# A change to a kernel

A Trainium2 kernel in raw Bass. Each change is traced through the code before it is run; then its result is given, and at the end why.

## The inputs

From the reference program:

~~~python
kernel_name = 'mk_recurrent_d1_jaxref_r4_1ce301'
~~~

The reference program's inputs, by name, type and shape:

~~~text
L0_attn_x: float32 [2, 2048, 256]
L0_attn_W_qkv: float32 [768, 256]
L0_attn_W_proj: float32 [256, 256]
L0_attn_b_proj: float32 [256]
L0_attn_ln_gamma: float32 [256]
L0_attn_ln_beta: float32 [256]
L0_attn_spatial_centers: float32 [256, 2]
L0_ffn_wqkv: float32 [2, 256, 1536]
L0_ffn_q_scale: float32 [2, 64]
L0_ffn_k_scale: float32 [2, 64]
L0_ffn_wo: float32 [2, 512, 256]
L0_ffn_ln_g: float32 [2, 256]
L0_ffn_ln_b: float32 [2, 256]
L0_ffn_w1: float32 [2, 256, 1364]
L0_ffn_b1: float32 [2, 1364]
L0_ffn_w2: float32 [2, 682, 256]
L0_ffn_b2: float32 [2, 256]
~~~

## The kernel

This version passes the check below. Parts that the changes do not touch are left out, as marked.

~~~python
from contextlib import ExitStack
import numpy as np
import concourse.bass as bass
from concourse import mybir
P = 128
F32 = mybir.dt.float32
BF16 = mybir.dt.bfloat16
ALU = mybir.AluOpType
ACT = mybir.ActivationFunctionType
AX = mybir.AxisListType
RMAX = bass.bass_isa.ReduceOp.max
BANK = 512
B, N, D = 2, 2048, 256
T = B * N
HEADS, HD = 16, 16
# ... lines 16 to 18 left out
CHUNK = 512
NCHUNK = T // CHUNK
JT = CHUNK // P
NMB = 2 * D // P
QC = N // CHUNK
KB = N // P
STEPS = B * QC * KB
GROUPS = B * QC
# ... lines 27 to 31 left out
LEAD = KB + 5
MSTEP = 13
PRING = 16
SRING = 3
ST_USES = STEPS + GROUPS
PAIRS = STEPS // 2
PV_USES = KB // 4 * 2
PVH = GROUPS * PV_USES
VW = 32
LAYERS = 2
WINDOW = 128
NWIN = N // WINDOW
LH, LD = 8, 64
INNER = LH * LD
PAIR = P // LD
NPAIR = LH // PAIR
# ... lines 48 to 53 left out
ITEMS = LAYERS * B
# ... lines 55 to 58 left out
HALF = CHUNK // 2
SUMS_STEP = 6
FIRST_STEP = 9
def build(nc, x, wqkT, wvT, wpT, b_proj, gamma, beta, centers, centersT, wqkv, qk_gain, qk_gain_swapped, rotary,
          wo, ln_gain, ln_bias, w1, b1, w2, b2, out):
    xT_dram = nc.dram_tensor("xT_scratch", (2, P, T), F32, kind="Internal").ap()
    q_dram = nc.dram_tensor("q_parts", (HEADS, PARTS * HD, T), BF16, kind="Internal").ap()
    k_dram = nc.dram_tensor("k_parts", (HEADS, PARTS * HD, T), BF16, kind="Internal").ap()
    res_dram = nc.dram_tensor("res_scratch", (T, D), F32, kind="Internal").ap()
    acc_dram = nc.dram_tensor("acc_scratch", (B, HEADS, P, N), F32, kind="Internal").ap()
    with ExitStack() as top:
        def sem(name):
            return top.enter_context(nc.semaphore(name))
# ... lines 72 to 76 left out
        wqkv_sb = keep("wqkv_sb", [P, LAYERS, 2, 3 * INNER], F32)
        w1_sb = keep("w1_sb", [P, LAYERS, 2, 2 * HB * HP], F32)
        w2_sb = keep("w2_sb", [HP, LAYERS, HB, D], F32)
        wp_sb = keep("wp_sb", [P, 2, D], F32)
        b1_sb = keep("b1_sb", [HP, LAYERS, 2 * HB], F32)
        b2_sb = keep("b2_sb", [P, LAYERS, 2], F32)
        lng_sb = keep("lng_sb", [P, LAYERS, 2], F32)
        lnb_sb = keep("lnb_sb", [P, LAYERS, 2], F32)
        gains = keep("gains", [P, LAYERS, 4, LD], F32)
# ... lines 86 to 104 left out
        xnT = phase1.enter_context(nc.sbuf_tensor("xnT", [P, 2, 2, CHUNK], F32))
# ... lines 106 to 110 left out
        rest = phase1.enter_context(nc.sbuf_tensor("rest", [P, NMB, CHUNK], F32))
        parts = phase1.enter_context(nc.sbuf_tensor("parts", [P, NMB, PARTS, CHUNK], BF16))
        phase1.close()
        q_aug = sb("q_aug", [P, B, N], BF16)
        k_aug = sb("k_aug", [P, B, N], BF16)
        v_cur = sb("v_cur", [P, B, KB, VW], F32)
        probs = sb("probs", [P, PRING, CHUNK], F32)
        acc_sb = sb("acc_sb", [P, CHUNK], F32)
        pair_max = sb("pair_max", [P, QC, 2], F32)
        row_max = sb("row_max", [P, QC], F32)
        shift = sb("shift", [P, QC, SHIFT_ROWS], BF16)
# ... lines 122 to 125 left out
        tables = fb("tables", [P, 4, LD])
        tab = fb("tab", [P, LAYERS, 4, LD])
# ... lines 128 to 131 left out
        xT = fb("xT", [P, LAYERS, B, 2, 1 + WINDOW])
        x1T = fb("x1T", [P, LAYERS, B, 2, 1 + WINDOW])
        kT = fb("kT", [P, LAYERS, B, NPAIR, 2 * WINDOW])
        vw = fb("vw", [P, LAYERS, B, 2, INNER])
# ... lines 136 to 161 left out
        wo_sb = fb("wo_sb", [P, LAYERS, NPAIR, D])
# ... lines 163 to 193 left out
        aug_loaded = [sem(f"aug_loaded{b}") for b in range(B)]
        v_copied = sem("v_copied")
        st_ready = sem("st_ready")
        smax_ready = sem("smax_ready")
        smax_read = sem("smax_read")
        max_step = sem("max_step")
        shift_ready = sem("shift_ready")
        shift_saved = sem("shift_saved")
        prob_ready = sem("prob_ready")
        bias_done = sem("bias_done")
        pv_done = sem("pv_done")
        acc_saved = sem("acc_saved")
        acc_stored = sem("acc_stored")
        phase1_end = sem("phase1_end")
# ... lines 208 to 213 stand in the diff
        final_in = [sem(f"final_in{b}") for b in range(B)]
        qk_ready = sem("qk_ready")
        v_ready = sem("v_ready")
        squares_done = sem("squares_done")
        norm_sums = sem("norm_sums")
        inv_norms = sem("inv_norms")
        q_crossed = sem("q_crossed")
        k_crossed = sem("k_crossed")
        k_added = sem("k_added")
        q_turned = sem("q_turned")
        k_turned = sem("k_turned")
        qT_done = sem("qT_done")
# ... lines 226 to 276 left out
        def parts_of(k):
            return (k // B) % LAYERS, k % B
# ... lines 279 to 286 left out
            return range(first, first + LH // 2)
        def is_final(k):
            return k % ITEMS >= ITEMS - B
        def final_of(i, k):
            return i * B + k % B
        def items(engine):
            yield 0, 0, True
            with engine.Fori(0, NWIN - 1) as i:
                for k in range(1, ITEMS + 1):
                    yield i, k, True
            for k in range(1, ITEMS):
                yield NWIN - 1, k, k < ITEMS - 1
# ... lines 299 to 310 stand in the diff
            sp.dma_start(wv_sb[:], wvT.rearrange("(k p) e -> p k e", p=P)).then_inc(consts_in, 16)
            sp.dma_start(gamma_sb[:], gamma.partition_broadcast(P)).then_inc(consts_in, 16)
            sp.dma_start(beta_sb[:], beta.partition_broadcast(P)).then_inc(consts_in, 16)
            sp.dma_start(bproj_sb[:], b_proj.partition_broadcast(P)).then_inc(consts_in, 16)
            sp.dma_start(crow[:], centersT.partition_broadcast(P)).then_inc(dist_in, 16)
            sp.dma_start(ccol[1:P, 0, :], centers[0:P - 1, :]).then_inc(dist_in, 16)
            sp.dma_start(ccol[0:1, 0, :], centers[0:1, :]).then_inc(dist_in, 16)
            sp.dma_start(ccol[:, 1, :], centers[P - 1:2 * P - 1, :]).then_inc(dist_in, 16)
            sp.dma_start(ccol[:, 2, :], centers[PTS - 1, :].partition_broadcast(P)).then_inc(dist_in, 16)
            xv = x.rearrange("b (c j p) d -> (b c) p j d", p=P, j=JT)
            def load(c, half):
                sp.dma_start(x_in[:, half], xv[c]).then_inc(x_loaded[half], 16)
            load(0, 0)
            load(1, 1)
            for u in range(2):
                nc.sync.sem_inc(xT_stored[u], 16)
            for mb in range(NMB):
                nc.sync.sem_inc(parts_stored[mb], 16 * PARTS)
            nc.sync.sem_inc(res_stored, 16)
            with nc.sync.Fori(0, NCHUNK // 2) as it:
                for u in range(2):
                    c = it * 2 + u
                    after_next = nc.sync.snap((c + 2) % NCHUNK)
                    token = nc.sync.snap(c * CHUNK)
                    sp.wait_ge(xn_ready, c + 1)
                    sp.dma_start(x_in[:, u], xv[bass.ds(after_next, 1)][0]).then_inc(x_loaded[u], 16)
                    sp.wait_ge(part3, c * NMB + 1)
                    sp.wait_ge(xnT_ready, c + 2)
                    sp.dma_start(xT_dram[:, :, bass.ds(token, CHUNK)].rearrange("k p t -> p k t"),
                                 xnT[:, u]).then_inc(xT_stored[u], 16)
                    for mb in range(NMB):
# ... lines 342 to 344 left out
                        dst = (q_dram if mb < 2 else k_dram)[heads:heads + P // HD, :, bass.ds(token, CHUNK)]
# ... lines 346 to 349 left out
                    sp.dma_start(res_dram[bass.ds(token, CHUNK), :].rearrange("(j p) d -> p j d", p=P),
# ... lines 351 to 358 left out
            nc.sync.sem_inc(phase1_end, 1)
            sp.wait_ge(phase1_end, 5)
            def load_aug(h, b):
                for dram, aug, first, single in ((q_dram, q_aug, 0, 0), (k_dram, k_aug, 1, 2)):
                    src = dram[bass.ds(h, 1), :, b * N:(b + 1) * N][0]
                    for row, part, n in ((0, first, 2), (2, single, 1), (3, 0, 3)):
                        sp.dma_start(aug[row * HD:(row + n) * HD, b, :],
                                     src[part * HD:(part + n) * HD]).then_inc(aug_loaded[b], 16)
            load_aug(0, 0)
            sp.dma_start(wqkv_sb[:], wqkv.rearrange("l (k p) e -> p l k e", p=P)).then_inc(ff_weights, 16)
            sp.dma_start(w1_sb[:], w1.rearrange("l (k p) e -> p l k e", p=P)).then_inc(ff_weights, 16)
            sp.dma_start(w2_sb[:], w2.rearrange("l (j p) e -> p l j e", p=HP)).then_inc(ff_weights, 16)
            sp.dma_start(wp_sb[:], wpT.rearrange("(k p) e -> p k e", p=P)).then_inc(ff_weights, 16)
            sp.dma_start(b1_sb[:], b1).then_inc(ff_weights, 16)
            sp.dma_start(b2_sb[:], b2).then_inc(ff_weights, 16)
            sp.dma_start(lng_sb[:], ln_gain).then_inc(ff_weights, 16)
            sp.dma_start(lnb_sb[:], ln_bias).then_inc(ff_weights, 16)
            for k, src in ((0, qk_gain), (1, qk_gain_swapped)):
                for l in range(LAYERS):
                    sp.dma_start(gains[:, l, k::2, :], src[l].partition_broadcast(P)).then_inc(ff_weights, 16)
# ... lines 379 to 407 stand in the diff
                    src = src.rearrange("h (g s d) t -> h g s d t", g=4, s=2)
                    for s_ in range(2):
                        for g in range(4):
                            sp.dma_start(heads_win[:, b, s_, f, g, :], src[:, g, s_]).then_inc(heads_in[b], 16)
            def load_finals(i):
                for b in range(B):
                    sp.wait_ge(result_stored[b], i * 16 + 16)
                    sp.dma_start(x_win[:, b], x[b, bass.ds(i * WINDOW, WINDOW), :]).then_inc(final_in[b], 16)
                    sp.dma_start(res_win[:, b], res_dram[bass.ds(i * WINDOW + b * N, WINDOW), :]).then_inc(final_in[b], 16)
            def store(i, b):
# ... lines 418 to 426 stand in the diff
                after = nc.sync.snap(i + 1)
                later = nc.sync.snap((i + 2) % NWIN)
                load_finals(i)
                for b in range(B):
                    sp.wait_ge(x_carried, at(i, b) + ITEMS)
                    load_window(after, b)
                for b in range(B):
                    sp.wait_ge(heads_ready, i * B + (b + 1))
                    load_heads(after, b)
                    if b == B - 1:
                        sp.wait_ge(tab_ready, i * LAYERS + 2 * LAYERS)
                        sp.dma_start(tables[:], rotary[bass.ds(later, 1)][0]).then_inc(tables_in, 16)
# ... lines 439 to 442 left out
            for b in range(B):
                sp.wait_ge(result_stored[b], 16 * (NWIN + 1))
                sp.wait_ge(final_in[b], 32 * NWIN)
                sp.wait_ge(x_window[b], 16 * NWIN)
                sp.wait_ge(heads_in[b], 16 * 16 * NWIN)
            sp.wait_ge(tables_in, 16 * (NWIN + 1))
        @block.gpsimd
        def _(pool):
# ... lines 451 to 458 left out
            with nc.gpsimd.Fori(0, NCHUNK) as c:
# ... lines 460 to 465 left out
                nc.gpsimd.tensor_tensor(xn2[:], xn2[:], gamma_sb[:].unsqueeze(1).to_broadcast([P, JT, D]),
                                        ALU.mult).then_inc(res_step, 1)
# ... lines 468 to 470 left out
            nc.gpsimd.sem_inc(phase1_end, 1)
# ... lines 472 to 476 left out
            pool.wait_ge(v_saved, NCHUNK + 1)
            pool.wait_ge(bias_ready, 1)
            with nc.gpsimd.Fori(0, HEADS) as h:
                pool.wait_ge(pv_done, h * PVH + 1)
                for b in range(B):
                    nc.gpsimd.tensor_copy(v_cur[:, b, :, 0:HD],
                                          v_all[:, b * KB:(b + 1) * KB, bass.ds(h * HD, HD)]).then_inc(v_copied, 1)
                    for kb in range(3):
                        step = b * QC * KB + kb
                        pool.wait_ge(prob_ready, h * STEPS + (step + 2))
                        rows = P if kb < 2 else 1
# ... lines 488 to 497 stand in the diff
            nc.gpsimd.memset(half_power[:], -0.5).then_inc(ff_const, 1)
            nc.gpsimd.memset(one[:], 1.0).then_inc(ff_const, 1)
# ... lines 500 to 523 stand in the diff
                pool.wait_ge(norm_sums, at(i, k, 4 - n, 4))
                nc.gpsimd.tensor_tensor(norm, norm, half_power[:], ALU.pow).then_inc(inv_norms, 1)
            def carry_keys(i, k):
                l, b = parts_of(k)
                pool.wait_ge(scores_done, at(i, k, 2, 2))
                move(kT[:, l, b, :, 0:WINDOW], kT[:, l, b, :, WINDOW:]).then_inc(k_carried, 1)
            def widen_sums(i, k):
                b = k % B
                pool.wait_ge(inv_rows, at(i, k))
                nc.gpsimd.tensor_tensor(oT[:, b].rearrange("p j (r d) -> p (j r) d", d=LD),
                                        row_sums[:, b].unsqueeze(2).to_broadcast([P, LH, LD]),
                                        one[:].unsqueeze(1).to_broadcast([P, LH, LD]), ALU.mult).then_inc(widened, 1)
# ... lines 536 to 540 left out
            def carry_inputs(i, k):
                l, b = parts_of(k)
                pool.wait_ge(x1_ready, at(i, k))
                move(xT[:, l, b, :, 0:1], xT[:, l, b, :, WINDOW:]).then_inc(x_carried, 1)
            def carry_values(i, k):
                l, b = parts_of(k)
                pool.wait_ge(o_done, at(i, k))
                move(vw[:, l, b, 0], vw[:, l, b, 1]).then_inc(v_carried, 1)
# ... lines 549 to 552 left out
            def next_table(i, k):
                pool.wait_ge(k_crossed, at(i, k + 1))
                pool.wait_ge(tables_in, i * 16 + (16 * (k // ITEMS) + 32))
                rotary_table(k // B % LAYERS)
# ... lines 557 to 564 left out
                nc.gpsimd.tensor_tensor(parts4[:, :, 0], parts4[:, :, 0], parts4[:, :, 1], ALU.add
                                        ).then_inc(heads_added, 1)
            def gate_branch(i, k):
                b, f = k % B, final_of(i, k)
                pool.wait_ge(tanh_done, f + 1)
                nc.gpsimd.tensor_tensor(silu[:, b], silu[:, b], one[:].to_broadcast([P, D]), ALU.add
                                        ).then_inc(result_step, 1)
                pool.wait_ge(y_kept, f + (1 + B))
                pool.wait_ge(result_step, f * 3 + 1)
                nc.gpsimd.tensor_tensor(silu[:, b], silu[:, b], y_tok[:, b], ALU.mult).then_inc(result_step, 1)
                pool.wait_ge(sum_ready, f + (1 + B))
                pool.wait_ge(result_step, f * 3 + 2)
# ... lines 577 to 585 stand in the diff
            for i, k, more in items(nc.gpsimd):
                widen_sums(i, k)
                if more:
                    invert_norms(i, k + 1, 1)
                invert_deviation(i, k)
                carry_inputs(i, k)
                if more:
                    invert_norms(i, k + 1, 0)
                if not is_final(k):
                    add_heads(i, k)
                carry_hidden(i, k)
                carry_values(i, k)
# ... lines 598 to 608 left out
        def _(act):
            act.wait_ge(dist_step, 5)
            nc.scalar.activation(dist[:], dist[:], ACT.Sqrt).then_inc(dist_sqrt, 1)
            nc.scalar.sem_inc(xnT_ready, 1)
            nc.scalar.sem_inc(v_saved, 1)
# ... lines 614 to 621 left out
            with nc.scalar.Fori(0, NCHUNK // 2) as it:
                for u in range(2):
# ... lines 624 to 637 left out
                    nc.scalar.copy(v_all[:, bass.ds(it * (2 * JT) + u * JT, JT), :],
                                   banks[:, 6:8, :].rearrange("p a (j d) -> p (a j) d", d=D)).then_inc(v_saved, 1)
            act.wait_ge(v_saved, NCHUNK + 1)
            nc.scalar.sem_inc(phase1_end, 1)
            act.wait_ge(phase1_end, 5)
            act.wait_ge(dist_scale, 1)
            nc.scalar.activation(bias_exp[:], dist[:], ACT.Exp, scale=dmax[:, 4:5]).then_inc(dist_exp, 1)
            def save_shift(group, use):
                b, qc = (group // QC) % B, group % QC
                nc.scalar.copy(q_aug[TERM_ROWS:AUG, b, qc * CHUNK:(qc + 1) * CHUNK],
                               banks[TERM_ROWS:AUG, use % SRING, 0:CHUNK // 2].bitcast(BF16)).then_inc(shift_saved, 1)
            def save_sums(h, group):
                act.wait_ge(pv_done, h * PVH + ((group + 1) * PV_USES + 1))
                act.wait_ge(acc_stored, (h * GROUPS + group) * 16 + 16)
                nc.scalar.copy(acc_sb[:], banks[:, 3, :]).then_inc(acc_saved, 1)
            nc.scalar.sem_inc(prob_ready, 1)
# ... lines 654 to 678 stand in the diff
                b = k % B
                act.wait_ge(qk_ready, at(i, k, n + 1, 2))
                nc.scalar.activation(squares[:, b, n], banks[:, lanes(b) + n, :], ACT.Square).then_inc(squares_done, 1)
            def keep_v(i, k):
                l, b = parts_of(k)
                act.wait_ge(v_ready, at(i, k))
                act.wait_ge(v_carried, at(i, k))
                nc.scalar.copy(vw[:, l, b, 1], banks[:, lanes(b) + 2, :]).then_inc(v_kept, 1)
            def keep_q(i, k):
                b = k % B
                act.wait_ge(qT_done, at(i, k))
                nc.scalar.copy(qT[:, b], banks[:, lanes(b) + 3, :]).then_inc(qT_kept, 1)
            def keep_k(i, k):
# ... lines 692 to 694 left out
                nc.scalar.copy(kT[:, l, b, :, WINDOW:],
# ... lines 696 to 765 left out
        def _(dve):
            dve.wait_ge(dist_in, 16 * 5)
            for kb in range(3):
                nc.vector.tensor_scalar(dist[:, kb, :], crow[:, 0, :], ccol[:, kb, 0:1], None, ALU.subtract)
                last = nc.vector.tensor_scalar(dtmp[:, kb, :], crow[:, 1, :], ccol[:, kb, 1:2], None, ALU.subtract)
            last.then_inc(dist_step, 1)
            dve.wait_ge(dist_step, 1)
            nc.vector.tensor_tensor(dist[:], dist[:], dist[:], ALU.mult).then_inc(dist_step, 1)
            nc.vector.tensor_tensor(dtmp[:], dtmp[:], dtmp[:], ALU.mult).then_inc(dist_step, 1)
# ... lines 775 to 780 left out
            nc.vector.tensor_scalar(dmax[:, 3:4], dmax[:, 1:2], DIST_MIN, -BIAS_STRENGTH, ALU.is_gt,
                                    ALU.mult).then_inc(dist_step, 1)
# ... lines 783 to 785 left out
            nc.vector.tensor_tensor(dmax[:, 4:5], dmax[:, 5:6], dmax[:, 3:4], ALU.mult).then_inc(dist_scale, 1)
            def layer_norm(c, n, src, dst, done):
# ... lines 788 to 795 left out
                nc.vector.tensor_tensor(between[:], between[:], between[:], ALU.mult)
                nc.vector.tensor_scalar(mv[:, n, :, 0], total[:, :, 0], 0.5, None, ALU.mult).then_inc(ln_dve[n], 1)
                dve.wait_ge(ln_dve[n], c * 5 + (3))
                nc.vector.scalar_tensor_tensor(between[:], between[:], D / 4.0, total[:, :, 1], ALU.mult,
                                               ALU.add).then_inc(ln_dve[n], 1)
                dve.wait_ge(ln_dve[n], c * 5 + (4))
                nc.vector.tensor_scalar(mv[:, n, :, 1], between[:], 1.0 / D, LN_EPS, ALU.mult, ALU.add
# ... lines 803 to 806 left out
                for j in range(JT):
                    last = nc.vector.tensor_scalar(dst[:, j, :], src[:, j, :], mv[:, n, j, 0:1], rstd[:, n, j:j + 1],
                                                   ALU.subtract, ALU.mult)
                last.then_inc(done, 1)
            nc.vector.sem_inc(rest_ready, NMB)
# ... lines 812 to 815 left out
            with nc.vector.Fori(0, NCHUNK // 2) as it:
# ... lines 817 to 830 left out
            nc.vector.sem_inc(phase1_end, 1)
# ... lines 832 to 837 left out
            def max_pair(before, t):
                q, half = (t // 2) % QC, t % 2
                dve.wait_ge(smax_ready, before + (t + 1))
                nc.vector.tensor_reduce(pair_max[:, q, half:half + 1], banks[:, 4 + 2 * (t % 2):6 + 2 * (t % 2), :],
                                        AX.XY, ALU.max).then_inc(smax_read, 1)
            def split_max(before, group):
                dve.wait_ge(smax_read, before * (PAIRS // GROUPS) + (group + 1) * (PAIRS // GROUPS) + 2)
                if group > 0:
                    dve.wait_ge(shift_saved, before + group)
                nc.vector.tensor_tensor(row_max[:], pair_max[:, :, 0], pair_max[:, :, 1], ALU.max).then_inc(max_step, 1)
                dve.wait_ge(max_step, before * 2 + (2 * group + 1))
                nc.vector.tensor_copy(shift[:, :, 0], row_max[:]).then_inc(max_step, 1)
                dve.wait_ge(max_step, before * 2 + (2 * group + 2))
                nc.vector.tensor_tensor(shift[:, :, 1], row_max[:], shift[:, :, 0], ALU.subtract).then_inc(shift_ready, 1)
            nc.vector.sem_inc(smax_read, 2)
            for t in range(PAIRS // GROUPS):
                max_pair(0, t)
# ... lines 855 to 872 stand in the diff
            H2 = LD // 2
            def cross(i, k, n, crossed_done):
                l, b = parts_of(k)
                if n == 0:
                    dve.wait_ge(tab_ready, i * LAYERS + (LAYERS * (k // ITEMS) + l + 1))
                dve.wait_ge(qk_ready, at(i, k, n + 1, 2))
                qk = banks[:, lanes(b) + n, :].rearrange("p (h d) -> p h d", d=LD)
                cos, sin = tab[:, l, 2 * n, :], tab[:, l, 2 * n + 1, :]
                cr = crossed[:, b, n].rearrange("p (h d) -> p h d", d=LD)
                nc.vector.tensor_tensor(turned[:, b, n].rearrange("p (h d) -> p h d", d=LD), qk,
                                        cos.unsqueeze(1).to_broadcast([P, LH, LD]), ALU.mult)
                for half in range(2):
                    o = slice(half * H2, (half + 1) * H2)
                    s_ = slice((1 - half) * H2, (2 - half) * H2)
                    last = nc.vector.tensor_tensor(cr[:, :, o], qk[:, :, s_],
                                                   sin[:, o].unsqueeze(1).to_broadcast([P, LH, H2]), ALU.mult)
# ... lines 889 to 893 left out
            def turn_k(i, k):
# ... lines 895 to 900 left out
                nc.vector.tensor_tensor(t8, t8, norms[:, b, LH:].unsqueeze(2).to_broadcast([P, LH, LD]),
                                        ALU.mult).then_inc(k_turned, 1)
# ... lines 903 to 908 left out
            def bound_norms(i, k, n):
# ... lines 910 to 912 left out
                nc.vector.tensor_scalar(norm, norm, NORM_MIN * NORM_MIN, 1.0 if n else QK_SCALE ** -2, ALU.max,
                                        ALU.mult).then_inc(norm_sums, 1)
            def largest(i, k, n):
# ... lines 916 to 920 left out
                nc.vector.sem_inc(scores_seen, 1)
# ... lines 922 to 931 left out
            def scale_o(i, k):
# ... lines 933 to 935 left out
                nc.vector.tensor_tensor(oT[:, b], banks[:, lanes(b), :].rearrange("p (j t) -> p j t", t=WINDOW),
                                        oT[:, b], ALU.mult).then_inc(o_kept, 1)
            def add_attention(i, k):
# ... lines 939 to 941 left out
                nc.vector.tensor_tensor(x1T[:, l, b, :, 1:], banks[:, lanes(b) + 1, 0:D]
                                        .rearrange("p (f t) -> p f t", t=WINDOW), xT[:, l, b, :, 1:],
                                        ALU.add).then_inc(x1_ready, 1)
            def normalise(i, k):
# ... lines 946 to 950 left out
                nc.vector.sem_inc(stats_seen, 1)
# ... lines 952 to 955 left out
                nc.vector.tensor_scalar(hn[:, b], h_tok, fmv[:, b, 0:1], fmv[:, b, 1:2],
                                        ALU.subtract, ALU.mult).then_inc(hn_ready, 1)
            def gate(i, k, part):
# ... lines 959 to 961 left out
                for j in range(4 * part, min(4 * part + 4, HB)):
                    last = nc.vector.scalar_tensor_tensor(
                        uT[:, b, j], banks[0:HP, lanes(b) + 2 + j // 4, (j % 4) * P:(j % 4 + 1) * P],
                        b1_sb[:, l, j:j + 1], gated[:, b, j], ALU.add, ALU.mult)
                last.then_inc(u_ready, 1)
            def add_hidden(i, k):
                l, b = parts_of(k)
                dve.wait_ge(w2_done, at(i, k))
                if l < LAYERS - 1:
                    dve.wait_ge(x_carried, at(i, k + B))
                    dst = xT[:, l + 1, b, :, 1:]
# ... lines 973 to 984 left out
            def scale_heads(i, k):
# ... lines 986 to 988 left out
                nc.vector.tensor_tensor(heads_T[:, b], heads_win[:, b, 0, :, 0, :], heads_win[:, b, 1, :, 0, :],
                                        ALU.mult).then_inc(heads_ready, 1)
# ... lines 991 to 1035 left out
        def _(pe):
            pe.wait_ge(pool_const, 2)
            pe.wait_ge(consts_in, 16 * NCONST)
            nc.tensor.sem_inc(xT_done, 1)
            nc.tensor.sem_inc(v_done, 1)
# ... lines 1041 to 1048 left out
            with nc.tensor.Fori(0, NCHUNK // 2) as it:
# ... lines 1050 to 1068 left out
            nc.tensor.sem_inc(phase1_end, 1)
            pe.wait_ge(phase1_end, 5)
            pe.wait_ge(dve_const, 1)
            def max_tile(before, t):
                pair, b, q, kq = t // 2, (t // (QC * KB)) % B, (t // (N // BANK)) % KB, t % (N // BANK)
                if t % 2 == 0:
                    pe.wait_ge(smax_read, before + (pair + 1))
                for m in range(0, P, CT):
                    last = nc.tensor.matmul(banks[m:m + CT, 4 + t % 4, :],
                                            q_aug[0:TERM_ROWS, b, q * P + m:q * P + m + CT],
                                            k_aug[0:TERM_ROWS, b, kq * BANK:(kq + 1) * BANK], start=True, stop=True)
                if t % 2 == 1:
                    last.then_inc(smax_ready, 1)
            def bank_free(h, first_step, use):
                first_use = use_of(first_step)
                if use < first_use + SRING:
                    pe.wait_ge(prob_ready, h * STEPS + (first_step + 1))
                    return
                group, kb = divmod(use - SRING, KB + 1)
                if kb == MSTEP + 1:
                    pe.wait_ge(shift_saved, h * GROUPS + (group + 2))
                else:
                    pe.wait_ge(prob_ready, h * STEPS + (group * KB + kb - (kb > MSTEP) + 2))
            def shift_rows(h, first_step, group, use):
                pe.wait_ge(shift_ready, h * GROUPS + (group + 1))
                bank_free(h, first_step, use)
                for j in range(JT):
                    last = nc.tensor.transpose(
                        banks[TERM_ROWS:AUG, (use - use_of(first_step)) % SRING, j * P // 2:(j + 1) * P // 2].bitcast(BF16),
                        shift[:, j, :], identb[:])
                last.then_inc(st_ready, 1)
            def scores_to_exp(h, first_step, step):
                group, kb, use = step // KB, step % KB, use_of(step)
                b, qc = (group // QC) % B, group % QC
                if kb == 0:
                    pe.wait_ge(shift_saved, h * GROUPS + (group + 1))
                    if group == QC:
                        pe.wait_ge(dve_const, 2)
                bank_free(h, first_step, use)
                for m in range(0, P, CT):
                    last = nc.tensor.matmul(banks[m:m + CT, (use - use_of(first_step)) % SRING, :],
                                            k_aug[0:AUG, b, kb * P + m:kb * P + m + CT],
                                            q_aug[0:AUG, b, qc * CHUNK:(qc + 1) * CHUNK], start=True, stop=True)
                last.then_inc(st_ready, 1)
            def weighted(h, group, first, half):
                b = group // QC
                if first == 0 and half == 0:
                    pe.wait_ge(acc_saved, h * GROUPS + (group + 1))
                    pe.wait_ge(v_copied, h * 2 + (3 + b))
                if half == 0:
                    if group % QC == 0 and first == 0:
                        pe.wait_ge(bias_done, h * 6 + (b * 3 + 3))
                    pe.wait_ge(prob_ready, h * STEPS + (group * KB + first + 5))
                cols = slice(half * HALF, (half + 1) * HALF)
                for g in range(4):
                    last = nc.tensor.matmul(banks[CT * g:CT * g + VW, 3, cols], v_cur[:, b, first + g, :],
                                            probs[:, (group * KB + first + g) % PRING, cols],
                                            start=(first == 0 and half == 0), stop=(first == KB - 4),
                                            skip_group_check=True)
                last.then_inc(pv_done, 1)
            nc.tensor.sem_inc(pv_done, 1)
            pe.wait_ge(aug_loaded[0], 16 * 6)
            for t in range(KB):
                max_tile(0, t)
# ... lines 1133 to 1162 stand in the diff
                if n == 0:
                    if l == 0:
                        pe.wait_ge(x_window[b], i * 16 + (16 * (k // ITEMS) + 16))
                    pe.wait_ge(x2_ready, at(i, k))
                for f in range(2):
                    last = nc.tensor.matmul(banks[:, lanes(b) + n, :], xT[:, l, b, f, 1 - f:1 - f + WINDOW],
                                            wqkv_sb[:, l, f, n * INNER:(n + 1) * INNER],
                                            start=(f == 0), stop=(f == 1))
                last.then_inc(qk_ready, 1)
            def project_v(i, k):
                l, b = parts_of(k)
                if l == 0:
                    pe.wait_ge(y_kept, final_of(i, k) + (B * (k // ITEMS) + 1))
                for f in range(2):
                    last = nc.tensor.matmul(banks[:, lanes(b) + 2, :], xT[:, l, b, f, 1 - f:1 - f + WINDOW],
# ... lines 1178 to 1182 left out
                if l == 0:
                    pe.wait_ge(sum_ready, final_of(i, k) + (B * (k // ITEMS) + 1))
                for j in range(NPAIR):
                    last = nc.tensor.transpose(banks[:, lanes(b) + 3, j * P:(j + 1) * P],
                                               turned[:, b, 0, j * P:(j + 1) * P], ident[:])
                last.then_inc(qT_done, 1)
            def transpose_k(i, k):
                b = k % B
                pe.wait_ge(k_turned, at(i, k))
                for j in range(NPAIR):
                    last = nc.tensor.transpose(banks[:, lanes(b), j * P:(j + 1) * P],
                                               turned[:, b, 1, j * P:(j + 1) * P], ident[:])
# ... lines 1195 to 1200 stand in the diff
                    pe.wait_ge(qT_kept, at(i, k))
                for j in range(NPAIR // 2):
                    for r in range(PAIR):
                        p = places(n)[j + r * (NPAIR // 2)]
                        rows = slice(r * LD, (r + 1) * LD)
                        col = (p % 2) * 2 * WINDOW
                        last = nc.tensor.matmul(banks[:, lanes(b) + p // 2, col:col + 2 * WINDOW],
                                                qT[rows, b, head_at(p) // 2, :], kT[rows, l, b, head_at(p) // 2, :],
                                                start=True, stop=True)
                last.then_inc(scores_done, 1)
            def transpose_probs(i, k, n):
                b = k % B
                pe.wait_ge(exp_done, at(i, k, n + 1, 2))
                for p in places(n):
                    for c in range(2):
                        col = ((p % 2) * 2 + c) * P
                        last = nc.tensor.transpose(banks[:, lanes(b) + p // 2, col:col + P],
                                                   masked[:, b, p, c * P:(c + 1) * P], ident[:])
                last.then_inc(pT_done, 1)
            def spread_sums(i, k):
                b = k % B
                pe.wait_ge(widened, at(i, k))
                pe.wait_ge(pT_kept, at(i, k, 2, 2))
                for j in range(NPAIR):
                    last = nc.tensor.transpose(banks[:, lanes(b) + 2, j * P:(j + 1) * P],
                                               oT[:, b, j, :], ident[:])
# ... lines 1227 to 1232 stand in the diff
                            hh = j * PAIR + r
                            last = nc.tensor.matmul(banks[r * LD:(r + 1) * LD, lanes(b), j * P:(j + 1) * P],
                                                    vw[:, l, b, c, hh * LD:(hh + 1) * LD], pT[:, b, place(hh), c, :],
                                                    start=(c == 0), stop=(c == 1))
# ... lines 1237 to 1242 stand in the diff
                        last = nc.tensor.matmul(banks[:, lanes(b) + 1, f * P:(f + 1) * P],
                                                wo_sb[:, l, j, f * P:(f + 1) * P], oT[:, b, j, :],
                                                start=(j == 0), stop=(j == NPAIR - 1))
                last.then_inc(wo_done, 1)
            def transpose_h(i, k):
                l, b = parts_of(k)
                pe.wait_ge(x1_ready, at(i, k))
                for f in range(2):
                    last = nc.tensor.transpose(banks[:, lanes(b) + 3, f * P:(f + 1) * P],
                                               x1T[:, l, b, f, 1 - f:1 - f + WINDOW], ident[:])
                last.then_inc(h_done, 1)
            def transpose_normed(i, k):
# ... lines 1255 to 1295 left out
            nc.tensor.sem_inc(proj_done, B)
# ... lines 1297 to 1330 left out
_INS = {
# ... lines 1332 to 1343 left out
    "rotary": lambda i: rotary_tables(),
    "wo": lambda i: i["L0_ffn_wo"],
# ... lines 1346 to 1352 left out
def rotary_tables():
    half = np.arange(0, LD, 2, dtype=np.float32)
    inv_freq = (np.float32(1.0) / np.float32(10000.0) ** (half / np.float32(LD))).astype(np.float32)
    t = np.arange(N, dtype=np.float32)
    freqs = np.concatenate([t[:, None] * inv_freq] * 2, axis=-1)
    base = (half + np.float32(0.4 * LD)) / np.float32(1.4 * LD)
    power = (t - np.float32(N // 2)) / np.float32(WINDOW // 2)
# ... lines 1360 to 1364 left out
    return np.ascontiguousarray(tabs.reshape(NWIN, WINDOW, 4, LD), dtype=np.float32)
# ... lines 1366 to 1374 left out
def kernel(**inputs):
# ... lines 1376 to 1385 left out
    out = nc.dram_tensor("out_0", (B, N, D), F32, kind="ExternalOutput").ap()
# ... lines 1387 to 1389 left out
~~~

## The check

Each version is built for the chip and then run in the instruction-level simulator with its race detector on. The run must end, and the outputs must be finite and agree with the reference within bounds. A version can fail by a data race, a semaphore race, a deadlock, NaN or inf, wrong values, a read of memory that it has not written, or a refusal by the build. The simulator fills memory that was never written with NaN and refuses most reads of bytes that still belong to an earlier tile. The race detector takes semaphore waits and drains, with what follows from them, as order. Queue order serves between TensorE's matmuls and transposes, except in the row-tile case below; on another engine it does not order a compute instruction's write after an earlier compute instruction's read, whatever the distance. It also counts as data races, when nothing orders them, two engines on one PSUM bank and 32-partition quadrant, reads included; two matmuls from different row tiles of one tiling mode into one bank and quadrant; and two Pool instructions in which different Q7 cores both read or both write the same 16 partitions, the cores being counted from each operand's start partition. A wait on an engine's compute instruction covers its earlier compute instructions. Most reads of SBUF or PSUM bytes last written under another tensor's name are refused, padding included.

## Change 1, to the kernel above

~~~diff
--- before.py
+++ after.py
@@ -208,6 +208,9 @@
         phase2_end = sem("phase2_end")
         ff_weights = sem("ff_weights")
         ff_const = sem("ff_const")
+        k_zeroed = sem("k_zeroed")
+        v_zeroed = sem("v_zeroed")
+        wo_in = sem("wo_in")
         tab_ready = sem("tab_ready")
         tables_in = sem("tables_in")
         x_window = [sem(f"x_window{b}") for b in range(B)]
@@ -299,12 +302,13 @@
         def use_of(step):
             return step + (step + KB - MSTEP - 1) // KB
         def turns(engine):
-            yield 0, range(FIRST_STEP)
-            with engine.Fori(0, HEADS) as h:
-                yield h, range(FIRST_STEP, FIRST_STEP + STEPS)
+            yield 0, range(FIRST_STEP), False
+            with engine.Fori(0, HEADS - 1) as h:
+                yield h, range(FIRST_STEP, FIRST_STEP + STEPS), False
+            yield HEADS - 1, range(FIRST_STEP, STEPS + SUMS_STEP + 1), True
         block = top.enter_context(nc.Block())
         NCONST = 5
-        FF_WEIGHTS = 16 * 13
+        FF_WEIGHTS = 16 * 12
         @block.sync
         def _(sp):
             sp.dma_start(wqk_sb[:], wqkT.rearrange("(k p) e -> p k e", p=P)).then_inc(consts_in, 16)
@@ -379,29 +383,37 @@
             nc.sync.sem_inc(acc_stored, 16)
             sp.wait_ge(st_ready, 1)
             load_aug(0, 1)
-            with nc.sync.Fori(0, HEADS) as h:
-                next_head = nc.sync.snap((h + 1) % HEADS)
+            def store_sums(h, group):
+                b, qc = group // QC, group % QC
+                sp.wait_ge(acc_saved, h * GROUPS + (group + 2))
+                sp.dma_start(acc_dram[b, bass.ds(h, 1), :, qc * CHUNK:(qc + 1) * CHUNK][0], acc_sb[:]
+                             ).then_inc(acc_stored, 16)
+            def load_window(w, b):
+                sp.dma_start(xT[:, 0, b, :, 1:], xT_dram[:, :, bass.ds(w * WINDOW + b * N, WINDOW)]
+                             .rearrange("k p t -> p k t")).then_inc(x_window[b], 16)
+            with nc.sync.Fori(0, HEADS - 1) as h:
+                next_head = nc.sync.snap(h + 1)
                 for group in range(GROUPS):
-                    b, qc = group // QC, group % QC
                     if group == QC - 1:
                         sp.wait_ge(st_ready, h * ST_USES + (STEPS // 2 + GROUPS // 2 + 1))
                         load_aug(next_head, 0)
                     if group == GROUPS - 1:
                         sp.wait_ge(st_ready, h * ST_USES + (ST_USES + 1))
                         load_aug(next_head, 1)
-                    sp.wait_ge(acc_saved, h * GROUPS + (group + 2))
-                    sp.dma_start(acc_dram[b, bass.ds(h, 1), :, qc * CHUNK:(qc + 1) * CHUNK][0], acc_sb[:]
-                                 ).then_inc(acc_stored, 16)
+                    store_sums(h, group)
+            for group in range(GROUPS):
+                store_sums(HEADS - 1, group)
+                if group == QC - 1:
+                    for b in range(B):
+                        load_window(0, b)
+                    sp.dma_start(tables[:], rotary[0]).then_inc(tables_in, 16)
             for b in range(B):
-                sp.wait_ge(aug_loaded[b], 16 * 6 * (HEADS + 1))
+                sp.wait_ge(aug_loaded[b], 16 * 6 * HEADS)
             sp.wait_ge(acc_stored, 16 * HEADS * GROUPS + 16)
             sp.wait_ge(phase2_end, 4)
-            sp.dma_start(wo_sb[:], wo.rearrange("l (k p) e -> p l k e", p=P)).then_inc(ff_weights, 16)
+            sp.dma_start(wo_sb[:], wo.rearrange("l (k p) e -> p l k e", p=P)).then_inc(wo_in, 16)
             for b in range(B):
                 nc.sync.sem_inc(result_stored[b], 16)
-            def load_window(w, b):
-                sp.dma_start(xT[:, 0, b, :, 1:], xT_dram[:, :, bass.ds(w * WINDOW + b * N, WINDOW)]
-                             .rearrange("k p t -> p k t")).then_inc(x_window[b], 16)
             def load_heads(w, b):
                 for f in range(2):
                     src = acc_dram[b, f * 8:(f + 1) * 8, :, bass.ds(w * WINDOW, WINDOW)]
@@ -418,9 +430,7 @@
                 sp.wait_ge(result_ready, i * B + (b + 1))
                 sp.dma_start(out[b, bass.ds(i * WINDOW, WINDOW), :], s_win[:, b]).then_inc(result_stored[b], 16)
             for b in range(B):
-                load_window(0, b)
                 load_heads(0, b)
-            sp.dma_start(tables[:], rotary[0]).then_inc(tables_in, 16)
             sp.wait_ge(tab_ready, LAYERS)
             sp.dma_start(tables[:], rotary[1]).then_inc(tables_in, 16)
             with nc.sync.Fori(0, NWIN - 1) as i:
@@ -488,10 +498,6 @@
                         tile = probs[0:rows, step % PRING, 1:PTS + 1]
                         nc.gpsimd.tensor_tensor(tile, tile, bias_exp[0:rows, kb, :], ALU.mult).then_inc(bias_done, 1)
             pool.wait_ge(bias_done, HEADS * 6)
-            nc.gpsimd.sem_inc(phase2_end, 1)
-            pool.wait_ge(phase2_end, 4)
-            nc.gpsimd.memset(kT[:], 0.0).then_inc(ff_const, 1)
-            nc.gpsimd.memset(vw[:], 0.0).then_inc(ff_const, 1)
             nc.gpsimd.memset(xT[:, 1], 0.0).then_inc(ff_const, 1)
             nc.gpsimd.memset(xT[:, 0, :, :, 0:1], 0.0).then_inc(ff_const, 1)
             nc.gpsimd.memset(x1T[:], 0.0).then_inc(ff_const, 1)
@@ -500,24 +506,31 @@
             nc.gpsimd.memset(mask_prev[:], 0.0).then_inc(ff_const, 1)
             nc.gpsimd.memset(mask[:, 0:WINDOW], MASKED).then_inc(ff_const, 1)
             nc.gpsimd.memset(mask[:, WINDOW:], 0.0).then_inc(ff_const, 1)
-            pool.wait_ge(ff_const, 10)
+            pool.wait_ge(ff_const, 8)
             nc.gpsimd.affine_select(out=mask_prev[:], in_=mask_prev[:], compare_op=ALU.is_ge, fill=MASKED, base=0,
                                     pattern=[[1, WINDOW]], channel_multiplier=-1).then_inc(ff_const, 1)
             nc.gpsimd.affine_select(out=mask[:, WINDOW:], in_=mask[:, WINDOW:], compare_op=ALU.is_ge, fill=MASKED,
                                     base=0, pattern=[[-1, WINDOW]], channel_multiplier=1).then_inc(ff_const, 1)
-            pool.wait_ge(ff_const, 12)
+            pool.wait_ge(ff_const, 10)
+            def rotary_table(l):
+                nc.gpsimd.tensor_tensor(tab[:, l], tables[:], gains[:, l], ALU.mult).then_inc(tab_ready, 1)
+            pool.wait_ge(ff_weights, FF_WEIGHTS)
+            pool.wait_ge(tables_in, 16)
+            for l in range(LAYERS):
+                rotary_table(l)
             for carried in (k_carried, v_carried, x_carried, x1_carried):
                 nc.gpsimd.sem_inc(carried, ITEMS)
             nc.gpsimd.sem_inc(mask_set, 1)
-            pool.wait_ge(ff_weights, FF_WEIGHTS)
+            nc.gpsimd.sem_inc(phase2_end, 1)
+            pool.wait_ge(phase2_end, 4)
+            nc.gpsimd.memset(kT[:, :, :, :, 0:WINDOW], 0.0).then_inc(k_zeroed, 1)
+            nc.gpsimd.memset(vw[:, :, :, 0], 0.0).then_inc(v_zeroed, 1)
             def move(dst, src):
                 shape = src.shape
                 ones = one[:]
                 while len(ones.shape) < len(shape):
                     ones = ones.unsqueeze(1)
                 return nc.gpsimd.tensor_tensor(dst, src, ones.to_broadcast(shape), ALU.mult)
-            def rotary_table(l):
-                nc.gpsimd.tensor_tensor(tab[:, l], tables[:], gains[:, l], ALU.mult).then_inc(tab_ready, 1)
             def invert_norms(i, k, n):
                 b = k % B
                 norm = norms[:, b, n * LH:(n + 1) * LH]
@@ -577,9 +590,6 @@
                 nc.gpsimd.tensor_tensor(s_win[:, b], s_win[:, b], silu[:, b], ALU.mult).then_inc(result_step, 1)
                 pool.wait_ge(result_step, f * 3 + 3)
                 nc.gpsimd.tensor_tensor(s_win[:, b], s_win[:, b], x_win[:, b], ALU.add).then_inc(result_ready, 1)
-            pool.wait_ge(tables_in, 16)
-            for l in range(LAYERS):
-                rotary_table(l)
             invert_norms(0, 0, 1)
             invert_norms(0, 0, 0)
             carry_keys(0, 0)
@@ -654,25 +664,27 @@
             nc.scalar.sem_inc(acc_saved, 1)
             act.wait_ge(st_ready, 1)
             save_shift(0, 0)
-            for h, steps in turns(nc.scalar):
+            for h, steps, ends in turns(nc.scalar):
                 first_use = use_of(steps[0])
                 for step in steps:
                     group, kb, use = step // KB, step % KB, use_of(step)
-                    act.wait_ge(st_ready, h * ST_USES + (use + 2))
+                    if kb == SUMS_STEP and group > 0:
+                        save_sums(h, group - 1)
+                    if ends and step >= STEPS:
+                        continue
+                    act.wait_ge(st_ready, h * ST_USES + (use + 2 - (ends and step > STEPS - KB + MSTEP)))
                     act.wait_ge(pv_done, h * PVH + (1 if step < PRING else (step - PRING) // 4 * 2 + 3))
                     nc.scalar.activation(probs[:, step % PRING, :], banks[:, (use - first_use) % SRING, :], ACT.Exp,
                                          scale=SCALE).then_inc(prob_ready, 1)
-                    if kb == MSTEP:
+                    if kb == MSTEP and not (ends and group + 1 == GROUPS):
                         act.wait_ge(st_ready, h * ST_USES + (use + 3))
                         save_shift(group + 1, use + 1 - first_use)
-                    if kb == SUMS_STEP and group > 0:
-                        save_sums(h, group - 1)
             act.wait_ge(acc_saved, HEADS * GROUPS + 1)
-            act.wait_ge(prob_ready, HEADS * STEPS + (FIRST_STEP + 1))
-            act.wait_ge(shift_saved, HEADS * GROUPS + 1)
+            act.wait_ge(prob_ready, HEADS * STEPS + 1)
+            act.wait_ge(shift_saved, HEADS * GROUPS)
             nc.scalar.sem_inc(phase2_end, 1)
             act.wait_ge(phase2_end, 4)
-            act.wait_ge(ff_const, 12)
+            act.wait_ge(ff_const, 10)
             act.wait_ge(ff_weights, FF_WEIGHTS)
             nc.scalar.sem_inc(y_kept, B)
             def square(i, k, n):
@@ -855,18 +867,19 @@
             split_max(0, 0)
             for t in range(PAIRS // GROUPS, (LEAD + 1) // 2 - 1):
                 max_pair(0, t)
-            for h, steps in turns(nc.vector):
+            for h, steps, ends in turns(nc.vector):
                 for step in steps:
-                    group, kb = step // KB, step % KB
                     tile = step + LEAD
+                    if ends and tile >= STEPS:
+                        continue
                     if tile % 2 == 1:
                         max_pair(h * PAIRS, tile // 2)
                     if tile % KB == KB - 1:
                         split_max(h * GROUPS, tile // KB)
-            dve.wait_ge(smax_read, HEADS * PAIRS + ((FIRST_STEP + LEAD) // 2 + 2))
+            dve.wait_ge(smax_read, HEADS * PAIRS + 2)
             nc.vector.sem_inc(phase2_end, 1)
             dve.wait_ge(phase2_end, 4)
-            dve.wait_ge(ff_const, 12)
+            dve.wait_ge(ff_const, 10)
             dve.wait_ge(ff_weights, FF_WEIGHTS)
             nc.vector.sem_inc(sum_ready, B)
             nc.vector.sem_inc(x2_ready, B)
@@ -1133,30 +1146,32 @@
             shift_rows(0, 0, 0, 0)
             for t in range(KB, LEAD):
                 max_tile(0, t)
-            for h, steps in turns(nc.tensor):
+            for h, steps, ends in turns(nc.tensor):
                 first_step = steps[0]
                 for step in steps:
                     group, kb = step // KB, step % KB
-                    if step > first_step:
+                    if step > first_step and not (ends and step >= STEPS):
                         scores_to_exp(h, first_step, step)
                     tile = step + LEAD
                     if tile == STEPS // 2:
                         pe.wait_ge(aug_loaded[1], h * 96 + 96)
-                    if tile == STEPS:
+                    if tile == STEPS and not ends:
                         pe.wait_ge(aug_loaded[0], h * 96 + 192)
-                    max_tile(h * PAIRS, tile)
+                    if not (ends and tile >= STEPS):
+                        max_tile(h * PAIRS, tile)
                     ago, first, half = PV_PLAN.get(kb, (-2 * GROUPS, 0, 0))
                     if group + ago >= 0:
                         weighted(h, group + ago, first, half)
                     if step == first_step:
                         scores_to_exp(h, first_step, step)
-                    if kb == MSTEP:
+                    if kb == MSTEP and not (ends and group + 1 >= GROUPS):
                         shift_rows(h, first_step, group + 1, use_of(step) + 1)
             pe.wait_ge(pv_done, HEADS * PVH + 1)
-            pe.wait_ge(prob_ready, HEADS * STEPS + (FIRST_STEP + 1))
             nc.tensor.sem_inc(phase2_end, 1)
-            pe.wait_ge(phase2_end, 4)
-            pe.wait_ge(ff_const, 12)
+            pe.wait_ge(prob_ready, HEADS * STEPS + 1)
+            pe.wait_ge(acc_saved, HEADS * GROUPS + 1)
+            pe.wait_ge(smax_read, HEADS * PAIRS + 2)
+            pe.wait_ge(ff_const, 10)
             pe.wait_ge(ff_weights, FF_WEIGHTS)
             def project(i, k, n):
                 l, b = parts_of(k)
@@ -1195,6 +1210,8 @@
                 last.then_inc(kT_done, 1)
             def scores(i, k, n):
                 l, b = parts_of(k)
+                if k == 0 and n == 0:
+                    pe.wait_ge(k_zeroed, 1)
                 if n == 0:
                     pe.wait_ge(v_kept, at(i, k))
                     pe.wait_ge(kT_kept, at(i, k))
@@ -1227,6 +1244,8 @@
                 last.then_inc(spread_done, 1)
             def weighted_values(i, k):
                 l, b = parts_of(k)
+                if k == 0:
+                    pe.wait_ge(v_zeroed, 1)
                 for j in range(NPAIR):
                     for c in range(2):
                         for r in range(PAIR):
@@ -1237,6 +1256,8 @@
                 last.then_inc(o_done, 1)
             def project_o(i, k):
                 l, b = parts_of(k)
+                if k == 0:
+                    pe.wait_ge(wo_in, 16)
                 pe.wait_ge(o_kept, at(i, k))
                 for f in range(2):
                     for j in range(NPAIR):
~~~

### Trace

1. Hunks in order.
   - Three semaphores are added: `k_zeroed`, `v_zeroed`, `wo_in`.
   - `turns` becomes a prologue, `Fori(0, HEADS - 1)`, and an unrolled last head over steps 9..134 with `ends=True`. `FF_WEIGHTS` drops to 16*12.
   - SP gains `store_sums`. The last head is unrolled; after group 3 it loads `xT` window 0 and `tables`. `aug_loaded` ends at 96*HEADS, and `wo_sb` signals `wo_in`.
   - SP's later window and table loads are removed.
   - Pool moves `phase2_end` after the constants, the rotary tables and the carried increments. Only the old halves of `kT` and `vw` are zeroed, after it.
   - ACT moves `save_sums` before the exp, and skips steps >= 128 and the last shift.
   - DVE skips tiles >= 128.
   - PE skips scores, maxima and the last shift, and replaces its `phase2_end` wait with explicit waits. `scores`, `weighted_values` and `project_o` gain waits at k == 0.

2. Constants: KB=16, STEPS=128, GROUPS=8, ST_USES=136, PV_USES=8, PVH=64, LEAD=21. `prob_ready`: 1 initial, 9 in the prologue, 15*128 in the loop, and steps 9..127 (119) at the end. The sum is 1+16*128, which equals `HEADS * STEPS + 1`.

3. `shift_saved`: `save_shift(0, 0)` gives 1. Eight per head follow at kb 13, less the last, so 1+127 = 128 = `HEADS * GROUPS`. PE drops `shift_rows` under the matching condition (group 7, step 125). DVE drops `split_max` at tile 143, and tile 127 still gives group 7. Its `shift_saved` waits go no higher than 15*8+7 = 127. These agree.

4. Does `st_ready` match on the last head? `use_of(125)`=132 and `use_of(126)`=134; use 133 was the dropped shift. Step 126 would wait for 136 but one increment is missing, so 135 is right. The condition `step > STEPS - KB + MSTEP` is step > 125, covering 126 and 127 only.
   Bank choice still uses `use - first_use` on both engines. `bank_free` for use 134 gives divmod(131, 17)=(7, 12), hence `prob_ready` offset 126, meaning step 124. Use 135 gives (7, 13), offset 127, step 125. No remaining use needs the missing shift.

5. `smax_read`: initial 2. Pairs 0..9 are read before the turns, and pairs continue through 63 of the last head (tile 127, step 106). The total is 16*64+2, as PE and DVE wait. `aug_loaded[b]`: one first load and 15 in the loop, 16*96 in all. PE's wait for the next head is guarded by `not ends`. SP at h=14 waits for 14*136+137, which step 127 of that head supplies.

6. `save_sums` now precedes the exp at kb 6. Can that deadlock? It waits for all eight uses of the preceding group. Their probabilities come from steps already issued to exp. PE at kb 6, 7 or 8 needs exps of steps three uses back, before kb 6. So a last `weighted` at kb <= 8 does not need the delayed exp.
   The passing turn covers steps 9..136, so a plan entry with ago -1 at kb >= 9 would lose group 7, and one with ago 0 at kb <= 8 would name group 8. Hence all ago -1 entries lie at kb <= 8, and the loop orders cannot form a cycle in mid-run.

7. The final turn stops at step 134, kb 6. `save_sums(15, 7)` waits for 15*64+65 = 1025, all PV uses. That holds if no plan entry lies at kb 7 or 8. `PV_PLAN` is left out, so this stays a residual risk. `acc_saved` then totals 1+128, matching all its waits.

8. SP's last head: `store_sums(15, g)` waits `acc_saved` 120+g+2, from 122 to 129. `bass.ds(h, 1)` with an integer has the form `load_aug(0, 0)` already used. `x_window` and `tables_in` each still receive the same number of loads, only earlier. `tables[:]` is reloaded after `tab_ready` reaches LAYERS, so the second load follows both reads.

9. Constants: the remaining memsets are two of `xT`, one of `x1T`, `half_power`, `one`, `mask_prev` and two of `mask`: 8, then two selects, 10. `ff_weights` carries eight plain loads and four `gains` loads, 12. `rotary_table` now runs after that wait, so `gains` is written. `wo_sb` is waited through `wo_in` before `project_o(0, 0)`, and later PE reads follow it in the queue.

10. Do `kT` and `vw` stay fully written? The memsets cover `0:WINDOW` and slot 0. `keep_k` and `keep_v` write the other halves, and `scores` waits `v_kept` and `kT_kept`.
    k == 0 occurs once, in the first item, because the Fori yields 1..ITEMS. The `k_zeroed` and `v_zeroed` waits therefore precede all later PE reads. `carry_keys` waits `scores_done`, which follows `k_zeroed`; `carry_values` waits `o_done`, which follows `v_zeroed`. That orders the overwrites. The `kT` operand has four free dimensions, within the 4-D layout that the Trainium skill's SBUF page gives.

11. PE no longer waits `phase2_end`. Its first PSUM writes follow `prob_ready` (score and shift banks, since the wait covers earlier ACT reads), `acc_saved` (bank 3) and `smax_read` (banks 4-7). The skill's PSUM page makes bank and quadrant the unit to guard; all eight banks are covered. `project` at n == 0 also waits `x2_ready`, first raised by DVE after its own `phase2_end`. There are still exactly four increments, and PE's follows `pv_done`. Pool's follows work that needs SP's `ff_weights` loads and its group-3 loads, so there is no cycle.

12. Early SBUF writes are the serious question: `xT`, `tables`, `tab`, `x1T` and the masks are written while the last head still uses `probs`, `v_cur` and `q_aug`. Do they share bytes? The definition of `fb` and the placing lines are left out.
    One constraint is visible. The passing Pool memsets waited only the four engines' `phase2_end`, with no wait for SP's last `acc_stored` or wrapped `aug_loaded[1]`. Sharing with `acc_sb` or the b = 1 augmented operands would already have raced.
    Sharing with Pool-only inputs such as `v_all` or `bias_exp` is closed for Pool's memsets by `pool.wait_ge(bias_done, HEADS * 6)`. For SP's DMA after group 3, nothing printed orders the b = 1 `v_all` copy, so that sharing would race. `kT`, `vw` and `wo_sb`, by contrast, stay behind `phase2_end`, which fits a layout where only those overlap live data. The printed lines show no overlap.

13. The DMA into `xT[:, 0, b, :, 1:]` and the memsets of `xT[:, 1]` and column 0 are disjoint. PE waits both `x_window` and `ff_const`. `xT_dram` was completed in phase 1.

14. The counts, waits and first writers all close. The riskiest new access is the early `load_window(0, b)` beside live second-half attention; its reader closes through `x_window`, while its address rests on unseen placement. The second risk is a plan entry at kb 7 or 8, which would hang the last head. No fault follows from the printed lines, so the forecast is a pass.

Verdict before the run: it passes the check (chance of passing: 69 in 100).

### Result

The version passed the check. It also gave the right result on a Trainium2 chip.

## Why change 1 passed

A near version failed with a semaphore race:

~~~text
SemaphoreRace: PE (I-8079) increments semaphore 141:st_ready from 2174 to 2175 and is not ordered after Activation (I-2493)'s wait for it >= 2173, which can be met by PE (I-8067) (incremented it to 2173) and also by this update: on hardware the wait may pass after either.
~~~

From that version to this one:

~~~diff
--- before.py
+++ after.py
@@ -673,5 +673,5 @@
                     if ends and step >= STEPS:
                         continue
-                    act.wait_ge(st_ready, h * ST_USES + (use + 2))
+                    act.wait_ge(st_ready, h * ST_USES + (use + 2 - (ends and step > STEPS - KB + MSTEP)))
                     act.wait_ge(pv_done, h * PVH + (1 if step < PRING else (step - PRING) // 4 * 2 + 3))
                     nc.scalar.activation(probs[:, step % PRING, :], banks[:, (use - first_use) % SRING, :], ACT.Exp,
@@ -1161,12 +1161,9 @@
                         max_tile(h * PAIRS, tile)
                     ago, first, half = PV_PLAN.get(kb, (-2 * GROUPS, 0, 0))
-                    if group + ago >= 0 and not (ends and group + ago >= GROUPS):
+                    if group + ago >= 0:
                         weighted(h, group + ago, first, half)
                     if step == first_step:
                         scores_to_exp(h, first_step, step)
-                    if ends and step == STEPS - KB + MSTEP:
-                        bank_free(h, first_step, use_of(step) + 1)
-                        nc.tensor.sem_inc(st_ready, 1)
-                    elif kb == MSTEP:
+                    if kb == MSTEP and not (ends and group + 1 >= GROUPS):
                         shift_rows(h, first_step, group + 1, use_of(step) + 1)
             pe.wait_ge(pv_done, HEADS * PVH + 1)
~~~

The change most easily breaks at `st_ready` in the last head, where the shift after step 125 is gone but its use, 133, is still counted by `use_of`. The line that keeps it right is `act.wait_ge(st_ready, h * ST_USES + (use + 2 - (ends and step > STEPS - KB + MSTEP)))`. Only steps 126 and 127 lose one, waiting for 2175 and 2176, which the matmuls of uses 134 and 135 now supply.

The near version kept `use + 2` and filled the gap with `nc.tensor.sem_inc(st_ready, 1)`. Its message fits exactly. With h = 15 the base is 2040, so the wait for 2173 is step 124 (use 131), I-8067 is that step's increment, and I-8079, from 2174 to 2175, is the filler. The filler's `bank_free` for use 133 waits only for step 123's exp. Uses 131 and 132 may still be in flight.

The deciding rule is in the Trainium skill's PSUM page: a semaphore op runs on the sequencer, which waits for earlier instructions to be dispatched, not completed. The filler could therefore stand in for an unfinished matmul, and step 124's exp could read an incomplete bank. The message states the same alternative. In this version every later increment rides on a matmul, and matmuls complete in program order.

The trace in hindsight. Step 4 decided it: "Step 126 would wait for 136 but one increment is missing, so 135 is right", that is 2175 against a base of 2040. Recounted, this holds, as do offsets 126 and 127 for uses 134 and 135. The trace did not consider why a bare filler increment would be unsafe.

Steps 6, 7 and 14 rested on the unseen `PV_PLAN`; the passing run settles that the turn ending at step 134 supplies every use. Step 12 left the placement of `xT` and `tables` open; the run found no overlap that the detector or the comparison would reject. The chip run separately gave the right result.

To carry over. When an unrolled last trip drops a producer, lower the later waits by the missing increments. A bare TensorE semaphore increment in its place can fire before earlier matmuls complete and satisfy their consumers' waits.
